# A change to a kernel

A Trainium2 kernel in raw Bass for eight cores. Each change is traced through the code before it is run; then its result is given, and at the end why.

## The inputs

From the reference program:

~~~python
kernel_name = 'mk_xattn_seq_d1_seqx_r8_f6de38'
~~~

The reference program's inputs, by name, type and shape, before any split over the cores:

~~~text
x: float32 [32, 56, 512]
ctx_4096: float32 [32, 1500, 512]
mask_BxS2_ik0: int32 [32, 1500]
L0_xattn_Wq: float32 [512, 512]
L0_xattn_bq: float32 [512]
L0_xattn_Wk: float32 [512, 512]
L0_xattn_bk: float32 [512]
L0_xattn_Wv: float32 [512, 512]
L0_xattn_bv: float32 [512]
L0_xattn_Wo: float32 [512, 512]
L0_xattn_bo: float32 [512]
L0_xattn_ln_g: float32 [512]
L0_xattn_ln_b: float32 [512]
~~~

## The kernel

This version passes the check below. Parts that the changes do not touch are left out, as marked.

~~~python
from contextlib import ExitStack
import concourse.bass as bass
from concourse import mybir
F32 = mybir.dt.float32
F32R = mybir.dt.float32r
I32 = mybir.dt.int32
ALU = mybir.AluOpType
ACT = mybir.ActivationFunctionType
AX = mybir.AxisListType
P = 128
B_ALL, L, S, D = 32, 56, 1500, 512
CORES = 8
B = B_ALL // CORES
NH, HD = 32, 16
KT = D // P
NG = 4
T = B * NG
SC = 125
NCH = S // SC
NP = 6
SP_ = S // NP
NQ = 3
SQ = S // NQ
NV = 3
NR = 3
DH = D // 2
NJ = 4
PW = 2 * L
HW = NJ * PW
NX = B * L
NT = 2
TR = NX // NT
SH = 4
NSH = NCH // SH
NPR = 6
KR = 96
EPS = 1e-5
MASKED = -3.0e38
FLOOR = -1.0e38
N_CONST = P + 4 + 3 * KT
def build_program(nc, ctxT, maskT, xT, x_rows, wqT, wkT, wvT, woT, constants, bo, ln_g, ln_b, out):
    with ExitStack() as ctx:
        def sb(name, shape, dt=F32):
            return ctx.enter_context(nc.sbuf_tensor(name + "_sb", shape, dt))
        def psum(name, shape):
            return ctx.enter_context(nc.psum_tensor(name, shape, F32))
        def sem(name):
            return ctx.enter_context(nc.semaphore(name))
        kk = sb("kk", [P, NJ, S], F32R)
        k_hi = sb("k_hi", [P, S], F32R)
        k_lo = sb("k_lo", [P, S], F32R)
        p_ring = sb("p_ring", [P, NPR, NCH, PW])
        v_sb = sb("v_sb", [P, NCH, D])
        q_nat = sb("q_nat", [P, 2, NG, B, L], F32R)
        q32 = sb("q32", [P, NG, NJ, L])
        qt = sb("qt", [P, 2, NJ, 2, L], F32R)
        p_sum = sb("p_sum", [P, 2, NJ, PW])
        m3 = sb("m3", [P, 2, 3], F32R)
        ident_r = sb("ident_r", [P, PW], F32R)
        o_rec = sb("o_rec", [P, L])
        o_odd = sb("o_odd", [P, L])
        att = sb("att", [P, NG, NX])
        ones = sb("ones", [P, 2, 32])
        const_sb = sb("const", [P, N_CONST])
        ident = const_sb[:, 0:P]
        head_mask = const_sb[:, P:P + 2]
        even_mask, odd_mask = const_sb[:, P + 2:P + 3], const_sb[:, P + 3:P + 4]
        bq_sb, bk_sb, bv_sb = (const_sb[:, at:at + KT] for at in range(P + 4, N_CONST, KT))
        eps = sb("eps", [P, 1])
        first_root = sb("first_root", [P, 1])
        stats = sb("stats", [P, NT, 6])
        mv = sb("mv", [P, NT, 2])
        std = sb("std", [P, NT])
        rstd = sb("rstd", [P, NT])
        nmean = sb("nmean", [P, 1])
        c_hi = sb("c_hi", [P, KT, S], F32R)
        c_lo = sb("c_lo", [P, KT, S], F32R)
        wk_hi = sb("wk_hi", [P, NG, KT, P], F32R)
        wk_lo = sb("wk_lo", [P, NG, KT, P], F32R)
        wv_hi = sb("wv_hi", [P, 2, KT, DH], F32R)
        wv_lo = sb("wv_lo", [P, 2, KT, DH], F32R)
        with ExitStack() as pieces:
            raw = pieces.enter_context(nc.sbuf_tensor("raw_sb", [P, NR, KT, SP_], F32))
# ... lines 84 to 86 left out
        stage = p_ring[:, :, :, :].rearrange("p r c n -> p (r c n)")
        x_raw = stage[:, 0:KT * NX].rearrange("p (k n) -> p k n", k=KT)
        at = KT * NX
        wq_raw = stage[:, at:at + KT * D].rearrange("p (k n) -> p k n", k=KT)
        at += KT * D
# ... lines 92 to 97 left out
        c_stage = v_flat[:, 6 * D:6 * D + NR * KT * SP_].rearrange("p (r k n) -> p r k n", r=NR, k=KT)
        q_raw = att
        q_flat = q_nat[:, :, :, :, :].rearrange("p s g b l -> p (s g b l)").bitcast(F32)
        wo_hi, wo_lo = (w[:, :, :, :].rearrange("p g k n -> p (g k n)").rearrange("p (g n) -> p g n", g=NG)
                        for w in (wk_hi, wk_lo))
        att_hi, att_lo = (w[:, 0].rearrange("p k n -> p (k n)")[:, 0:NG * NX].rearrange("p (g n) -> p g n", g=NG)
                          for w in (wv_hi, wv_lo))
        y = q_flat[:, 0:NT * D].rearrange("p (i n) -> p i n", i=NT)
# ... lines 106 to 108 left out
        ps_v = psum("ps_v", [P, 512])
        ps_rows = psum("ps_rows", [P, NQ, 512])
        ps_keys = [psum(f"ps_keys{i}", [P, 512]) for i in range(2)]
        ps_o = psum("ps_o", [P, 512])
        m_raw = ps_rows[:, 0, 504:506]
        q_banks = [ps_rows[:, 0], ps_rows[:, 1], ps_rows[:, 2], ps_keys[0]]
        out_banks = [ps_k, ps_v]
        wk_loaded = [sem(f"wk_loaded{i}") for i in range(2)]
# ... lines 117 to 147 left out
        q_lo_ready = sem("q_lo_ready")
        mask_ready = sem("mask_ready")
        qt_ready = sem("qt_ready")
        kproj_done = sem("kproj_done")
        k_hi_ready = sem("k_hi_ready")
        k_lo_ready = sem("k_lo_ready")
        vproj_done = sem("vproj_done")
        v_ready = sem("v_ready")
        rows_done = sem("rows_done")
        raw_max_ready = sem("raw_max_ready")
        max_hi_ready = sem("max_hi_ready")
        max_ready = sem("max_ready")
        max_turned = sem("max_turned")
        max_row_ready = sem("max_row_ready")
        keys_done = sem("keys_done")
        exp_done = sem("exp_done")
        sum_ready = sem("sum_ready")
        tree_step = sem("tree_step")
        tail_sum_ready = sem("tail_sum_ready")
        pv_done = sem("pv_done")
        rec_ready = sem("rec_ready")
        odd_ready = sem("odd_ready")
        even_ready = sem("even_ready")
        att_ready = sem("att_ready")
        wo_hi_ready = sem("wo_hi_ready")
        wo_lo_ready = sem("wo_lo_ready")
        att_hi_ready = sem("att_hi_ready")
        att_lo_ready = sem("att_lo_ready")
        xb_ready = sem("xb_ready")
        out_done = sem("out_done")
        y_ready = sem("y_ready")
        stats_ready = sem("stats_ready")
        mv_ready = sem("mv_ready")
        std_ready = sem("std_ready")
        rstd_ready = sem("rstd_ready")
        nmean_ready = sem("nmean_ready")
        yn_ready = sem("yn_ready")
        yg_ready = sem("yg_ready")
        y_first_ready = sem("y_first_ready")
        y_last_ready = sem("y_last_ready")
        LAST = T - 1
        LO_V = (0, 1, 3, 5)
        def piece(b, i):
            return c_stage[:, i - NR] if b == 0 and i >= NR else raw[:, i % NR]
        def piece_loaded(b, i):
            if b == 0:
                return (stage_loaded[i - NR], 16) if i >= NR else (raw_loaded[i], 16)
            return raw_loaded[i % NR], (2 * b + i // NR) * 16
        def low_split(b, i):
            if b == 0:
                if i in LO_V:
                    return c_lo_ready_v, LO_V.index(i) + 1
                return c_lo_ready, (2, 4).index(i) + 1
            return c_lo_ready, 2 + (b - 1) * NP + i + 1
        def parts(t):
            if t == 0:
                return ("k", 0), ("k", 1), ("v", 0), ("k", 2), ("v", 1), ("v", 2)
            return ("k", 0), ("k", 1), ("k", 2), ("v", 0), ("v", 1), ("v", 2)
        def part_bank(t, kind, i):
            return (ps_k, ps_v)[parts(t).index((kind, i)) % 2]
        def bank_taken(t, kind, i):
            n = parts(t).index((kind, i))
            if n < 2 and t == 0:
                return None
            u, (was, j) = (t, parts(t)[n - 2]) if n >= 2 else (t - 1, parts(t - 1)[n + 4])
            return (k_lo_ready, u * NQ + j + 1) if was == "k" else (v_ready, u * NV + j + 1)
        def last_sum(j, i):
            if (j, i) in ((2, 2), (3, 1)):
                return p_sum[0:SC, LAST % 2, j]
            return p_sum[0:SC, (LAST + 1) % 2, ((2, 0), (3, 0), (3, 2)).index((j, i))]
        def key_bank(n):
            return ps_keys[n % 2] if n < NJ * T * NSH - 1 else out_banks[0]
        block = ctx.enter_context(nc.Block())
        @block.sync
        def _(sp):
            def load_piece(b, i):
                if b:
                    before, j = (0, i) if b == 1 and i < NR else divmod(b * NP + i - NR, NP)
                    sp.wait_ge(c_hi_ready, before * NP + j + 1)
                    sp.wait_ge(*low_split(before, j))
                sp.dma_start(piece(b, i), ctxT[b, i]).then_inc(piece_loaded(b, i)[0], 16)
            def load_queries(b):
                sp.wait_ge(qt_ready, b * NG)
                for j in range(NJ):
                    for s, half in enumerate((0, 0, 1)):
                        sp.dma_start(q32[32 * s:32 * s + 32, :, j],
                                     q_nat[32 * j:32 * j + 32, half, :, b].bitcast(F32)).then_inc(q32_loaded, 16)
            def load_keys(t, j):
                sp.wait_ge(k_lo_ready, (t + 1) * NQ)
                if t:
                    sp.wait_ge(keys_done, ((t - 1) * NJ + j + 1) * NSH)
                rows = slice(32 * j, 32 * j + 32)
                sp.dma_start(kk[0:32, j].bitcast(F32), k_hi[rows].bitcast(F32)).then_inc(kk_loaded[j], 16)
                sp.dma_start(kk[32:64, j].bitcast(F32), k_lo[rows].bitcast(F32)).then_inc(kk_loaded[j], 16)
                sp.dma_start(kk[64:96, j].bitcast(F32), k_hi[rows].bitcast(F32)).then_inc(kk_loaded[j], 16)
                if t % NG == 0 and t:
                    mask_row(t // NG, j)
            def mask_row(b, j):
                sp.dma_start(kk[KR:KR + 1, j].bitcast(F32),
                             kk[100 + b:101 + b, 0].bitcast(F32)).then_inc(mask_row_loaded[j], 16)
# ... lines 248 to 272 left out
            for t in range(1, T):
                b, g = divmod(t, NG)
                if g == NG - 1 and b < B - 1:
                    load_queries(b + 1)
                    load_piece(b + 1, 3)
                    load_piece(b + 1, 4)
                load_keys(t, 0)
                load_keys(t, 1)
                if g == NG - 1 and b < B - 1:
                    load_piece(b + 1, 5)
                load_keys(t, 2)
                load_keys(t, 3)
                if g == 0 and b < B - 1:
                    sp.wait_ge(kk_loaded[NJ - 1], 48 * (t + 1))
                    for i in range(NR):
                        load_piece(b + 1, i)
                if t == (B - 1) * NG:
# ... lines 290 to 293 left out
                    sp.wait_ge(q32_loaded, (B - 1) * 12 * 16)
                    sp.dma_start(y[0:TR], x_rows.rearrange("(i p) n -> p i n", p=TR)).then_inc(x_in, 16)
                    sp.dma_start(g_out, ln_g.partition_broadcast(P)).then_inc(ln_loaded, 16)
            sp.wait_ge(qt_ready, T)
            sp.dma_start(b_out, ln_b.partition_broadcast(P)).then_inc(ln_loaded, 16)
            for i, ready in ((0, y_first_ready), (1, y_last_ready)):
                sp.wait_ge(ready, 1)
                sp.dma_start(out[i * TR:(i + 1) * TR], y[0:TR, i]).then_inc(out_stored, 16)
            sp.wait_ge(out_stored, 16 * NT)
        @block.tensor
        def _(pe):
            def project_q():
                pe.wait_ge(x_loaded, 16)
                pe.wait_ge(wq_loaded, 16)
                for g in range(NG):
                    for k in range(KT):
                        mm = nc.tensor.matmul(q_banks[g][:, 0:NX], wq_raw[:, k, g * P:(g + 1) * P],
                                              x_raw[:, k], start=(k == 0), stop=(k == KT - 1))
                    mm.then_inc(qproj_done, 1)
            def project_k(t, q, steps=range(KT)):
                b, g = divmod(t, NG)
# ... lines 315 to 330 left out
                if steps[-1] == KT - 1:
                    mm.then_inc(kproj_done, 1)
            def project_v(t, first, end):
                g = t % NG
                h = g // 2
                for step in range(first, end):
                    n, c, k = step // 8, step // 4 % 2, step % 4
                    if step % 8 == 0:
                        if t == 0 and n == 0:
                            pe.wait_ge(wv_lo_ready, 1)
                        if t == 2 and n == 0:
                            pe.wait_ge(wv_lo_last_ready, 1)
                        if bank_taken(t, "v", n):
                            pe.wait_ge(*bank_taken(t, "v", n))
                    at = ((g % 2) * 2 * NV + 2 * n + c) * SC
                    keys = slice(at, at + SC)
                    bank = part_bank(t, "v", n)[0:SC, c * DH:(c + 1) * DH]
                    hi, lo = c_hi[:, k, keys], c_lo[:, k, keys]
                    nc.tensor.matmul(bank, hi, wv_hi[:, h, k], start=(k == 0), stop=False)
                    nc.tensor.matmul(bank, hi, wv_lo[:, h, k], start=False, stop=False)
                    mm = nc.tensor.matmul(bank, lo, wv_hi[:, h, k], start=False, stop=(k == KT - 1))
                    if step % 8 == 7:
                        mm.then_inc(vproj_done, 1)
            def score_rows(u):
                t, j = divmod(u, NJ)
# ... lines 356 to 365 left out
                for c in range(NQ):
                    mm = nc.tensor.matmul(ps_rows[0:PW, c, 0:SQ], q, kk[0:KR + 1, j, c * SQ:(c + 1) * SQ],
                                          start=True, stop=True)
                mm.then_inc(rows_done, 1)
            def turn_max(u):
                pe.wait_ge(max_ready, u + 1)
                nc.tensor.matmul(ps_rows[0:3, 0, 0:PW], m3[0:PW, u % 2], ident_r[0:PW],
                                 start=True, stop=True).then_inc(max_turned, 1)
            def score_keys(u, i):
                t, j = divmod(u, NJ)
                n = u * NSH + i
                if i == 0:
                    pe.wait_ge(max_row_ready, u + 1)
                if n == NJ * T * NSH - 1:
                    pe.wait_ge(y_ready, 1)
                elif n >= 2:
                    pe.wait_ge(exp_done, n - 1)
                q = qt[0:KR + 3, t % 2, j].rearrange("p h l -> p (h l)")
                for c in range(SH):
                    at = (i * SH + c) * SC
                    mm = nc.tensor.matmul(key_bank(n)[0:SC, c * PW:(c + 1) * PW], kk[0:KR + 3, j, at:at + SC], q,
                                          start=True, stop=True)
                mm.then_inc(keys_done, 1)
            def times_v(t, i=None):
                g = t % NG
                if i is None:
                    pe.wait_ge(exp_done, (t + 1) * NJ * NSH)
                else:
                    pe.wait_ge(exp_done, ((t + 1) * NJ - 1) * NSH + i + 1)
                if i is None or i == 0:
                    if t:
                        pe.wait_ge(att_ready, t)
                    if g % 2 == 0:
                        pe.wait_ge(v_ready, (t + 2) * NV)
                    elif t == LAST:
                        pe.wait_ge(v_ready, T * NV)
                for c in range(NCH) if i is None else range(i * SH, (i + 1) * SH):
                    for j in range(NJ):
                        at = g * P + 32 * j
                        nc.tensor.matmul(
                            ps_o[32 * j:32 * j + 32, 0:PW], v_sb[0:SC, c, at:at + 32],
                            p_ring[0:SC, (t * NJ + j) % NPR, c],
                            start=(c == 0), stop=(c == NCH - 1), skip_group_check=True)
            def add_sums(j, sums, first=True, last=True):
                for h in range(2):
                    mm = nc.tensor.matmul(
                        ps_o[32 * j:32 * j + 32, PW:PW + L], ones[0:SC, h], sums[:, h * L:(h + 1) * L],
                        start=(first and h == 0), stop=(last and h == 1), skip_group_check=True)
                return mm
            def denominators(t):
                pe.wait_ge(sum_ready, (t + 1) * NJ)
                for j in range(NJ):
                    mm = add_sums(j, p_sum[0:SC, t % 2, j])
                mm.then_inc(pv_done, 1)
            def last_denominators_first():
                pe.wait_ge(tail_sum_ready, 4)
                pe.wait_ge(sum_ready, LAST * NJ + 1)
                add_sums(0, p_sum[0:SC, LAST % 2, 0])
                add_sums(1, p_sum[0:SC, LAST % 2, 1])
                add_sums(2, last_sum(2, 0), last=False)
                add_sums(3, last_sum(3, 0), last=False)
                add_sums(2, last_sum(2, 2), first=False)
            def last_denominators_rest():
                pe.wait_ge(sum_ready, LAST * NJ + 2)
                add_sums(3, last_sum(3, 1), first=False, last=False)
                pe.wait_ge(sum_ready, LAST * NJ + 3)
                add_sums(3, last_sum(3, 2), first=False).then_inc(pv_done, 1)
            def out_product(i, g):
                if i == 0 and g == 0:
                    pe.wait_ge(v_ready, T * NV - 1)
                if i == 1 and g == 0:
                    pe.wait_ge(v_ready, T * NV)
                bank, rows = out_banks[i][0:TR, :], slice(i * TR, (i + 1) * TR)
                if i == 1 and g == NG - 1:
                    pe.wait_ge(att_ready, T)
                    mm = nc.tensor.matmul(bank, att[:, g, rows], wo_out[:, g], start=False, stop=True)
                else:
                    if i == 0:
                        pe.wait_ge(wo_lo_ready, g + 1)
                    pe.wait_ge(att_lo_ready, 1 if i == 0 else g + 2)
                    nc.tensor.matmul(bank, att_hi[:, g, rows], wo_hi[:, g], start=(g == 0), stop=False)
                    nc.tensor.matmul(bank, att_hi[:, g, rows], wo_lo[:, g], start=False, stop=False)
                    mm = nc.tensor.matmul(bank, att_lo[:, g, rows], wo_hi[:, g], start=False, stop=(g == NG - 1))
                if g == NG - 1:
                    mm.then_inc(out_done, 1)
            def add_residual():
                pe.wait_ge(xb_ready, 1)
                nc.tensor.matmul(out_banks[1][0:TR, :], ident[0:TR, 0:TR], y[0:TR, 1], start=False, stop=False)
            def project_first_k(q):
                for i in (2 * q, 2 * q + 1):
# ... lines 456 to 459 left out
                bank = part_bank(0, "k", q)[:, 0:SQ]
                keys = slice(q * SQ, (q + 1) * SQ)
                for k in range(KT):
                    nc.tensor.matmul(bank, wk_hi[:, 0, k], c_hi[:, k, keys], start=(k == 0), stop=False)
                    nc.tensor.matmul(bank, wk_lo[:, 0, k], c_hi[:, k, keys], start=False, stop=False)
                for i in (2 * q, 2 * q + 1):
                    pe.wait_ge(*low_split(0, i))
                for k in range(KT):
                    mm = nc.tensor.matmul(bank, wk_hi[:, 0, k], c_lo[:, k, keys], start=False, stop=(k == KT - 1))
                mm.then_inc(kproj_done, 1)
            project_first_k(0)
            project_first_k(1)
# ... lines 472 to 613 left out
        def _(act):
            def split_hi(b, i):
                act.wait_ge(*piece_loaded(b, i))
                if b:
                    act.wait_ge(kproj_done, (b * NG - 1) * NQ + i // 2 + 1)
                    if i >= NV:
                        act.wait_ge(vproj_done, (b * NG - 1) * NV + i - NV + 1)
                nc.scalar.copy(c_hi[:, :, i * SP_:(i + 1) * SP_], piece(b, i)).then_inc(c_hi_ready, 1)
            def evict_k_hi(t, q):
                g = t % NG
                act.wait_ge(kproj_done, t * NQ + q + 1)
                if t and q == 0:
                    for j in range(NJ):
                        act.wait_ge(kk_loaded[j], 48 * t)
                nc.scalar.activation(k_hi[:, q * SQ:(q + 1) * SQ], part_bank(t, "k", q)[:, 0:SQ], ACT.Identity,
                                     bias=bk_sb[:, g:g + 1]).then_inc(k_hi_ready, 1)
            def evict_v(t, n):
                g = t % NG
                act.wait_ge(vproj_done, t * NV + n + 1)
                if t >= NG and g % 2 == 0 and n == 0:
                    act.wait_ge(pv_done, t - 2)
                if t == 0 and n == 1:
                    act.wait_ge(mask_loaded, 32)
                    for j in range(NJ):
                        act.wait_ge(mask_row_loaded[j], 16)
                if t == 1 and n == 0:
                    act.wait_ge(c_lo_ready, 2)
                    act.wait_ge(c_lo_ready_v, len(LO_V))
                c = (g % 2) * 2 * NV + 2 * n
                half = slice((g // 2) * DH, (g // 2 + 1) * DH)
                nc.scalar.copy(v_sb[0:SC, c:c + 2, half], part_bank(t, "v", n)[0:SC, :].rearrange(
                    "p (c n) -> p c n", c=2)).then_inc(v_ready, 1)
            def evict_max(u):
                t, j = divmod(u, NJ)
                act.wait_ge(max_turned, u + 1)
                nc.scalar.copy(qt[KR:KR + 3, t % 2, j], ps_rows[0:3, 0, 0:PW].rearrange(
                    "p (h l) -> p h l", h=2)).then_inc(max_row_ready, 1)
            def exps(u, parts_of_unit):
                if u >= NPR:
                    act.wait_ge(pv_done, (u - NPR) // NJ + 1)
                for i in parts_of_unit:
                    n = u * NSH + i
                    act.wait_ge(keys_done, n + 1)
                    nc.scalar.activation(p_ring[0:SC, u % NPR, i * SH:(i + 1) * SH],
                                         key_bank(n)[0:SC, 0:SH * PW].rearrange("p (c n) -> p c n", c=SH),
                                         ACT.Exp).then_inc(exp_done, 1)
            def split_wo_hi(g):
                if g == 0:
                    act.wait_ge(wo_loaded, 32)
                    act.wait_ge(kproj_done, T * NQ)
                nc.scalar.copy(wo_hi[:, g], wo_out[:, g]).then_inc(wo_hi_ready, 1)
            def split_att_hi(groups, rows, ready):
                act.wait_ge(att_ready, ready)
                nc.scalar.copy(att_hi[:, groups, rows], att[:, groups, rows]).then_inc(att_hi_ready, 1)
            AB, C = (0, 1), (2,)
            def split_wk_hi(i):
                groups = (slice(0, 1), slice(1, NG))[i]
                act.wait_ge(wk_loaded[i], 16)
                nc.scalar.copy(wk_hi[:, groups], wk_raw[:, groups]).then_inc(wk_hi_ready, 1)
            def split_wv_hi(h):
                act.wait_ge(wv_loaded[h], 16)
                nc.scalar.copy(wv_hi[:, h], wv_raw[:, h]).then_inc(wv_hi_ready, 1)
# ... lines 676 to 717 left out
            exps(3, AB)
            evict_v(1, 2)
            for t in range(2, LAST):
                b, g = divmod(t, NG)
                u = (t - 1) * NJ
                ahead = g == NG - 1 and b < B - 1
                evict_max(u)
                exps(u - 1, C)
# ... lines 726 to 742 left out
                exps(u + 2, AB)
                evict_v(t, 0)
                if ahead:
                    split_hi(b + 1, 3)
                evict_max(u + 3)
                exps(u + 2, C)
                exps(u + 3, AB)
                evict_v(t, 1)
                if ahead:
                    split_hi(b + 1, 4)
                evict_v(t, 2)
            u = (LAST - 1) * NJ
            evict_max(u)
# ... lines 756 to 763 left out
            evict_max(u + 2)
            exps(u + 1, C)
            exps(u + 2, AB)
            split_wo_hi(0)
            act.wait_ge(vproj_done, (T - 2) * NV)
            split_att_hi(slice(0, NG), slice(0, TR), 2 * NG)
            split_wo_hi(1)
            evict_max(u + 3)
            exps(u + 2, C)
            evict_v(LAST, 0)
            exps(u + 3, AB)
            split_wo_hi(2)
            split_wo_hi(3)
            for g in range(2):
                split_att_hi(g, slice(TR, NX), T - NG + g + 1)
            u = LAST * NJ
            evict_max(u)
            exps(u - 1, C)
            evict_v(LAST, 1)
            exps(u, AB)
            evict_max(u + 1)
            evict_v(LAST, 2)
            exps(u, C)
            exps(u + 1, AB)
            evict_max(u + 2)
            exps(u + 1, C)
            exps(u + 2, AB)
            split_att_hi(2, slice(TR, NX), T - 1)
            evict_max(u + 3)
            exps(u + 2, C)
            exps(u + 3, AB)
            exps(u + 3, C)
            act.wait_ge(consts_set, 1)
            nc.scalar.activation(first_root[:, :], eps[:, :], ACT.Sqrt)
            def root(i):
                act.wait_ge(mv_ready, i + 1)
                nc.scalar.activation(std[0:TR, i:i + 1], mv[0:TR, i, 1:2], ACT.Sqrt,
                                     bias=eps[0:TR, :]).then_inc(std_ready, 1)
            root(0)
            act.wait_ge(nmean_ready, 1)
            act.wait_ge(rstd_ready, 1)
            nc.scalar.activation(y[0:TR, 0], y[0:TR, 0], ACT.Identity, bias=nmean[0:TR, :],
                                 scale=rstd[0:TR, 0:1]).then_inc(yn_ready, 1)
            root(1)
        @block.vector
        def _(dve):
            def split_lo(i):
                dve.wait_ge(c_hi_ready, i + 1)
                keys = slice(i * SP_, (i + 1) * SP_)
                nc.vector.tensor_tensor(c_lo[:, :, keys], piece(0, i), c_hi[:, :, keys].bitcast(F32),
                                        ALU.subtract).then_inc(c_lo_ready_v, 1)
            def evict_k_lo(t, q):
                g = t % NG
                cols = slice(q * SQ, (q + 1) * SQ)
                dve.wait_ge(k_hi_ready, t * NQ + q + 1)
                nc.vector.scalar_tensor_tensor(
                    out=k_lo[:, cols], in0=part_bank(t, "k", q)[:, 0:SQ], scalar=bk_sb[:, g:g + 1],
                    in1=k_hi[:, cols].bitcast(F32), op0=ALU.add, op1=ALU.subtract).then_inc(k_lo_ready, 1)
            def row_max(u):
                m = m_raw[0:PW, u % 2:u % 2 + 1]
                hi = m3[0:PW, u % 2, 1:2]
                dve.wait_ge(rows_done, u + 1)
                nc.vector.tensor_reduce(m, ps_rows[0:PW, :, 0:SQ], AX.XY, ALU.max).then_inc(raw_max_ready, 1)
                dve.wait_ge(raw_max_ready, u + 1)
                nc.vector.tensor_scalar(hi, m, FLOOR, None, ALU.max).then_inc(max_hi_ready, 1)
                dve.wait_ge(max_hi_ready, u + 1)
                nc.vector.scalar_tensor_tensor(out=m3[0:PW, u % 2, 2:3], in0=m, scalar=FLOOR, in1=hi.bitcast(F32),
                                               op0=ALU.max, op1=ALU.subtract).then_inc(max_ready, 1)
            def chunk_sum(u):
                t, j = divmod(u, NJ)
                dve.wait_ge(exp_done, (u + 1) * NSH)
                if t >= 2 and j == 0:
                    dve.wait_ge(pv_done, t - 1)
                nc.vector.tensor_reduce(p_sum[0:SC, t % 2, j], p_ring[0:SC, u % NPR].rearrange("p c n -> p n c"),
                                        AX.X, ALU.add).then_inc(sum_ready, 1)
            def part_sum(j, i):
                u = LAST * NJ + j
                dve.wait_ge(exp_done, u * NSH + i + 1)
                if (j, i) == (3, 2):
                    dve.wait_ge(pv_done, LAST)
                nc.vector.tensor_reduce(last_sum(j, i), p_ring[0:SC, u % NPR, i * SH:(i + 1) * SH].rearrange("p c n -> p n c"),
                                        AX.X, ALU.add).then_inc(sum_ready, 1)
            def normalise(t):
                b, g = divmod(t, NG)
                dve.wait_ge(pv_done, t + 1)
                nc.vector.reciprocal(o_rec[:, :], ps_o[:, PW:PW + L]).then_inc(rec_ready, 1)
                dve.wait_ge(rec_ready, t + 1)
                nc.vector.scalar_tensor_tensor(
                    out=o_odd[:, :], in0=ps_o[:, L:PW], scalar=odd_mask, in1=o_rec[:, :],
                    op0=ALU.mult, op1=ALU.mult).then_inc(odd_ready, 1)
                nc.vector.scalar_tensor_tensor(
                    out=ps_o[:, 0:L], in0=ps_o[:, 0:L], scalar=even_mask, in1=o_rec[:, :],
                    op0=ALU.mult, op1=ALU.mult).then_inc(even_ready, 1)
                dve.wait_ge(odd_ready, t + 1)
                dve.wait_ge(even_ready, t + 1)
                nc.vector.scalar_tensor_tensor(
                    out=att[:, g, b * L:(b + 1) * L], in0=ps_o[:, 0:L], scalar=bv_sb[:, g:g + 1],
                    in1=o_odd[:, :], op0=ALU.add, op1=ALU.add).then_inc(att_ready, 1)
            def split_wk_lo(i):
                groups = (slice(0, 1), slice(1, NG))[i]
                dve.wait_ge(wk_hi_ready, i + 1)
                nc.vector.tensor_tensor(wk_lo[:, groups], wk_raw[:, groups], wk_hi[:, groups].bitcast(F32),
                                        ALU.subtract).then_inc(wk_lo_ready, 1)
            nc.vector.memset(ones[:, :, :], 0.0).then_inc(ones_cleared, 1)
            dve.wait_ge(ones_cleared, 1)
            for h in range(2):
                nc.vector.memset(ones[:, h, HD * h:HD * (h + 1)], 1.0)
            nc.vector.memset(eps[:, :], EPS)
            nc.vector.memset(m3[:, :, :].bitcast(F32), 1.0).then_inc(consts_set, 1)
            split_wk_lo(0)
            split_lo(0)
            split_lo(1)
            split_lo(3)
            dve.wait_ge(consts_loaded, 16)
            evict_k_lo(0, 0)
            dve.wait_ge(wv_hi_ready, 1)
            nc.vector.tensor_tensor(wv_lo[:, 0], wv_raw[:, 0], wv_hi[:, 0].bitcast(F32),
                                    ALU.subtract).then_inc(wv_lo_ready, 1)
            evict_k_lo(0, 1)
            split_lo(5)
            dve.wait_ge(mask_loaded, 16)
            nc.vector.tensor_scalar(mask_bias, mask_i, 0, MASKED, ALU.is_equal, ALU.mult).then_inc(mask_ready, 1)
            nc.vector.tensor_copy(ident_r[:, :], ident[:, 0:PW]).then_inc(ident_ready, 1)
            evict_k_lo(0, 2)
            split_wk_lo(1)
            for g in range(NG):
                dve.wait_ge(qproj_done, g + 1)
                nc.vector.tensor_scalar(q_raw[:, g], q_banks[g][:, 0:NX], bq_sb[:, g:g + 1], HD ** -0.5,
                                        ALU.add, ALU.mult).then_inc(q_raw_ready, 1)
            for g in range(NG):
                dve.wait_ge(q_hi_ready, g + 1)
# ... lines 895 to 941 left out
            def statistics(i, rows):
                nc.vector.bn_stats(stats[0:TR, i], rows).then_inc(stats_ready, 1)
                dve.wait_ge(stats_ready, i + 1)
                nc.vector.bn_aggr(mv[0:TR, i], stats[0:TR, i]).then_inc(mv_ready, 1)
            def root_inverse(i):
                dve.wait_ge(std_ready, i + 1)
                nc.vector.reciprocal(rstd[0:TR, i:i + 1], std[0:TR, i:i + 1]).then_inc(rstd_ready, 1)
            u = LAST * NJ
            row_max(u + 1)
# ... lines 951 to 955 left out
            dve.wait_ge(xb_ready, 1)
            nc.vector.tensor_tensor(y[0:TR, 0], out_banks[0][0:TR, :], y[0:TR, 0], ALU.add).then_inc(y_ready, 1)
            dve.wait_ge(y_ready, 1)
            statistics(0, y[0:TR, 0])
# ... lines 960 to 964 left out
            nc.vector.scalar_tensor_tensor(
                out=nmean[0:TR, :], in0=mv[0:TR, 0, 0:1], scalar=-1.0, in1=rstd[0:TR, 0:1],
                op0=ALU.mult, op1=ALU.mult).then_inc(nmean_ready, 1)
            normalise(LAST)
            dve.wait_ge(out_done, 2)
# ... lines 970 to 972 left out
            nc.vector.scalar_tensor_tensor(
                out=y[0:TR, 1], in0=out_banks[1][0:TR, :], scalar=mv[0:TR, 1, 0:1], in1=g_out[0:TR, :],
                op0=ALU.subtract, op1=ALU.mult).then_inc(yg_ready, 1)
            root_inverse(1)
            dve.wait_ge(rstd_ready, 2)
            dve.wait_ge(yg_ready, 1)
            nc.vector.scalar_tensor_tensor(
                out=y[0:TR, 1], in0=y[0:TR, 1], scalar=rstd[0:TR, 1:2], in1=b_out[0:TR, :],
                op0=ALU.mult, op1=ALU.add).then_inc(y_last_ready, 1)
        @block.gpsimd
        def _(pool):
            def split_lo(b, i):
                pool.wait_ge(c_hi_ready, b * NP + i + 1)
                keys = slice(i * SP_, (i + 1) * SP_)
                nc.gpsimd.tensor_tensor(c_lo[:, :, keys], piece(b, i), c_hi[:, :, keys].bitcast(F32),
                                        ALU.subtract).then_inc(c_lo_ready, 1)
            def query_blocks(t):
                b, g = divmod(t, NG)
                if b:
                    pool.wait_ge(q32_loaded, b * 12 * 16)
                else:
                    pool.wait_ge(q32_set_act, 6)
                    pool.wait_ge(q32_set_dve, 6)
                if t >= 2:
                    pool.wait_ge(keys_done, (t - 1) * NJ * NSH)
                nc.gpsimd.tensor_tensor(
                    qt[0:KR, t % 2], q32[0:KR, g].unsqueeze(2).to_broadcast([KR, NJ, 2, L]),
                    head_mask[0:KR].unsqueeze(1).unsqueeze(3).to_broadcast([KR, NJ, 2, L]),
                    ALU.mult).then_inc(qt_ready, 1)
            nc.gpsimd.memset(qt[KR:KR + 3, :, :, :, :].bitcast(F32), 1.0)
            nc.gpsimd.memset(kk[KR:KR + 3, :, :].bitcast(F32), -1.0).then_inc(rows_set, 1)
# ... lines 1004 to 1011 left out
            for t in range(1, T):
# ... lines 1013 to 1015 left out
                query_blocks(t)
                if g == NG - 1 and b < B - 1:
                    for i in range(NP - 1):
                        split_lo(b + 1, i)
            def split_wo_lo(g):
                pool.wait_ge(wo_hi_ready, g + 1)
                nc.gpsimd.tensor_tensor(wo_lo[:, g], wo_out[:, g], wo_hi[:, g].bitcast(F32),
                                        ALU.subtract).then_inc(wo_lo_ready, 1)
            def split_att_lo(groups, rows, ready):
                pool.wait_ge(att_hi_ready, ready)
                nc.gpsimd.tensor_tensor(att_lo[:, groups, rows], att[:, groups, rows],
                                        att_hi[:, groups, rows].bitcast(F32), ALU.subtract).then_inc(att_lo_ready, 1)
            split_wo_lo(0)
            split_att_lo(slice(0, NG), slice(0, TR), 1)
            for g in range(1, NG):
                split_wo_lo(g)
            for g in range(2):
                split_att_lo(g, slice(TR, NX), g + 2)
            pool.wait_ge(wo_loaded, 32)
            pool.wait_ge(x_in, 16)
            nc.gpsimd.tensor_tensor(y[0:TR], y[0:TR], bo_out[0:TR, :].unsqueeze(1).to_broadcast([TR, NT, D]),
                                    ALU.add).then_inc(xb_ready, 1)
            tree = v_sb[0:SC, 0:6, 0:PW]
            for j in range(2):
                u = LAST * NJ + j
                part = p_ring[0:SC, u % NPR]
                pool.wait_ge(exp_done, (u + 1) * NSH)
                if j == 0:
                    pool.wait_ge(pv_done, LAST - 1)
                else:
                    pool.wait_ge(tail_sum_ready, j)
                nc.gpsimd.tensor_tensor(tree, part[:, 0:6], part[:, 6:12], ALU.add).then_inc(tree_step, 1)
                pool.wait_ge(tree_step, 3 * j + 1)
                nc.gpsimd.tensor_tensor(tree[:, 0:3], tree[:, 0:3], tree[:, 3:6], ALU.add).then_inc(tree_step, 1)
                pool.wait_ge(tree_step, 3 * j + 2)
                nc.gpsimd.tensor_tensor(tree[:, 0], tree[:, 0], tree[:, 1], ALU.add).then_inc(tree_step, 1)
                pool.wait_ge(tree_step, 3 * j + 3)
                nc.gpsimd.tensor_tensor(p_sum[0:SC, LAST % 2, j], tree[:, 0], tree[:, 2],
                                        ALU.add).then_inc(tail_sum_ready, 1)
            split_att_lo(2, slice(TR, NX), 4)
            part = p_ring[0:SC, (LAST * NJ + 2) % NPR]
            pool.wait_ge(exp_done, (LAST * NJ + 2) * NSH + 2)
            pool.wait_ge(tail_sum_ready, 2)
            pool.wait_ge(pv_done, LAST)
            nc.gpsimd.tensor_tensor(tree[:, 0:4], part[:, 0:4], part[:, 4:8], ALU.add).then_inc(tree_step, 1)
            pool.wait_ge(tree_step, 7)
            nc.gpsimd.tensor_tensor(tree[:, 0:2], tree[:, 0:2], tree[:, 2:4], ALU.add).then_inc(tree_step, 1)
            pool.wait_ge(tree_step, 8)
            nc.gpsimd.tensor_tensor(last_sum(2, 0), tree[:, 0], tree[:, 1], ALU.add).then_inc(tail_sum_ready, 1)
            part = p_ring[0:SC, (LAST * NJ + 3) % NPR]
            pool.wait_ge(exp_done, (LAST * NJ + 3) * NSH + 1)
            pool.wait_ge(tail_sum_ready, 3)
            nc.gpsimd.tensor_tensor(tree[:, 0:2], part[:, 0:2], part[:, 2:4], ALU.add).then_inc(tree_step, 1)
            pool.wait_ge(tree_step, 9)
            nc.gpsimd.tensor_tensor(last_sum(3, 0), tree[:, 0], tree[:, 1], ALU.add).then_inc(tail_sum_ready, 1)
            pool.wait_ge(ln_loaded, 32)
            pool.wait_ge(yn_ready, 1)
            nc.gpsimd.tensor_tensor(y[0:TR, 0], y[0:TR, 0], g_out[0:TR, :], ALU.mult).then_inc(yn_ready, 1)
            pool.wait_ge(yn_ready, 2)
            nc.gpsimd.tensor_tensor(y[0:TR, 0], y[0:TR, 0], b_out[0:TR, :], ALU.add).then_inc(y_first_ready, 1)
def kernel(x, ctx_4096, mask_BxS2_ik0, L0_xattn_Wq, L0_xattn_bq, L0_xattn_Wk, L0_xattn_bk,
           L0_xattn_Wv, L0_xattn_bv, L0_xattn_Wo, L0_xattn_bo, L0_xattn_ln_g, L0_xattn_ln_b):
    import numpy as np
    import concourse.bacc as bacc
    from concourse.bass_utils import run_bass_kernel_spmd
    def c(a):
        return np.ascontiguousarray(a)
    def weight(w):
        return c(np.asarray(w).T.reshape(KT, P, D).transpose(1, 0, 2).reshape(P, KT * D))
    def column(v):
        return c(np.asarray(v).reshape(KT, P).T)
    x = np.asarray(x)
    context = np.asarray(ctx_4096)
    mask = np.asarray(mask_BxS2_ik0)
    rows = np.arange(P)
    head_mask = ((rows[:, None] // HD) % 2 == np.arange(2)[None, :]).astype(np.float32)
    shared = {
        "wqT": weight(L0_xattn_Wq), "woT": weight(L0_xattn_Wo),
# ... lines 1094 to 1100 left out
    for core in range(CORES):
        mine = slice(core * B, (core + 1) * B)
        in_maps.append({
            "ctxT": c(context[mine].reshape(B, NP, SP_, KT, P).transpose(0, 1, 4, 3, 2)),
            "maskT": c(mask[mine]),
            "xT": c(x[mine].reshape(NX, KT, P).transpose(2, 1, 0)),
            "x_rows": c(x[mine].reshape(NX, D)), **shared})
    nc = bacc.Bacc("TRN2", target_bir_lowering=False, num_devices=1)
    ap = {n: nc.dram_tensor(n, a.shape, mybir.dt.from_np(a.dtype), kind="ExternalInput").ap()
          for n, a in in_maps[0].items()}
    out = nc.dram_tensor("out", (NX, D), F32, kind="ExternalOutput").ap()
    build_program(nc, ap["ctxT"], ap["maskT"], ap["xT"], ap["x_rows"], ap["wqT"], ap["wkT"],
                  ap["wvT"], ap["woT"], ap["constants"], ap["bo"], ap["ln_g"], ap["ln_b"], out)
    r = run_bass_kernel_spmd(nc, in_maps, core_ids=list(range(CORES)))
    return np.concatenate([r.results[core]["out"].reshape(B, L, D) for core in range(CORES)])
~~~

## The check

Each version is built for the chip and then run in the instruction-level simulator with its race detector on. The run must end, and the outputs must be finite and agree with the reference within bounds. A version can fail by a data race, a semaphore race, a deadlock, NaN or inf, wrong values, a read of memory that it has not written, or a refusal by the build. The simulator fills memory that was never written with NaN and refuses most reads of bytes that still belong to an earlier tile.

## Change 1, to the kernel above

~~~diff
--- before.py
+++ after.py
@@ -58,6 +58,7 @@
         m3 = sb("m3", [P, 2, 3], F32R)
         ident_r = sb("ident_r", [P, PW], F32R)
         o_rec = sb("o_rec", [P, L])
+        o_both = sb("o_both", [P, L])
         o_odd = sb("o_odd", [P, L])
         att = sb("att", [P, NG, NX])
         ones = sb("ones", [P, 2, 32])
@@ -166,8 +167,10 @@
         tail_sum_ready = sem("tail_sum_ready")
         pv_done = sem("pv_done")
         rec_ready = sem("rec_ready")
+        products_done = sem("products_done")
+        both_ready = sem("both_ready")
+        biased_ready = sem("biased_ready")
         odd_ready = sem("odd_ready")
-        even_ready = sem("even_ready")
         att_ready = sem("att_ready")
         wo_hi_ready = sem("wo_hi_ready")
         wo_lo_ready = sem("wo_lo_ready")
@@ -402,10 +405,12 @@
                 for c in range(NCH) if i is None else range(i * SH, (i + 1) * SH):
                     for j in range(NJ):
                         at = g * P + 32 * j
-                        nc.tensor.matmul(
+                        mm = nc.tensor.matmul(
                             ps_o[32 * j:32 * j + 32, 0:PW], v_sb[0:SC, c, at:at + 32],
                             p_ring[0:SC, (t * NJ + j) % NPR, c],
                             start=(c == 0), stop=(c == NCH - 1), skip_group_check=True)
+                if t == LAST and i == NSH - 1:
+                    mm.then_inc(products_done, 1)
             def add_sums(j, sums, first=True, last=True):
                 for h in range(2):
                     mm = nc.tensor.matmul(
@@ -782,9 +787,9 @@
             evict_v(LAST, 1)
             exps(u, AB)
             evict_max(u + 1)
-            evict_v(LAST, 2)
             exps(u, C)
             exps(u + 1, AB)
+            evict_v(LAST, 2)
             evict_max(u + 2)
             exps(u + 1, C)
             exps(u + 2, AB)
@@ -845,20 +850,26 @@
                                         AX.X, ALU.add).then_inc(sum_ready, 1)
             def normalise(t):
                 b, g = divmod(t, NG)
-                dve.wait_ge(pv_done, t + 1)
+                if t == LAST:
+                    dve.wait_ge(products_done, 1)
+                else:
+                    dve.wait_ge(pv_done, t + 1)
+                nc.vector.tensor_scalar(o_odd[:, :], ps_o[:, L:PW], odd_mask, None, ALU.mult).then_inc(odd_ready, 1)
+                dve.wait_ge(odd_ready, t + 1)
+                nc.vector.scalar_tensor_tensor(
+                    out=o_both[:, :], in0=ps_o[:, 0:L], scalar=even_mask, in1=o_odd[:, :],
+                    op0=ALU.mult, op1=ALU.add).then_inc(both_ready, 1)
+                dve.wait_ge(both_ready, t + 1)
+                if t == LAST:
+                    dve.wait_ge(pv_done, T)
                 nc.vector.reciprocal(o_rec[:, :], ps_o[:, PW:PW + L]).then_inc(rec_ready, 1)
+                nc.vector.scalar_tensor_tensor(
+                    out=o_odd[:, :], in0=ps_o[:, PW:PW + L], scalar=bv_sb[:, g:g + 1], in1=o_both[:, :],
+                    op0=ALU.mult, op1=ALU.add).then_inc(biased_ready, 1)
+                dve.wait_ge(biased_ready, t + 1)
                 dve.wait_ge(rec_ready, t + 1)
-                nc.vector.scalar_tensor_tensor(
-                    out=o_odd[:, :], in0=ps_o[:, L:PW], scalar=odd_mask, in1=o_rec[:, :],
-                    op0=ALU.mult, op1=ALU.mult).then_inc(odd_ready, 1)
-                nc.vector.scalar_tensor_tensor(
-                    out=ps_o[:, 0:L], in0=ps_o[:, 0:L], scalar=even_mask, in1=o_rec[:, :],
-                    op0=ALU.mult, op1=ALU.mult).then_inc(even_ready, 1)
-                dve.wait_ge(odd_ready, t + 1)
-                dve.wait_ge(even_ready, t + 1)
-                nc.vector.scalar_tensor_tensor(
-                    out=att[:, g, b * L:(b + 1) * L], in0=ps_o[:, 0:L], scalar=bv_sb[:, g:g + 1],
-                    in1=o_odd[:, :], op0=ALU.add, op1=ALU.add).then_inc(att_ready, 1)
+                nc.vector.tensor_tensor(att[:, g, b * L:(b + 1) * L], o_odd[:, :], o_rec[:, :],
+                                        ALU.mult).then_inc(att_ready, 1)
             def split_wk_lo(i):
                 groups = (slice(0, 1), slice(1, NG))[i]
                 dve.wait_ge(wk_hi_ready, i + 1)
@@ -1052,7 +1063,6 @@
                 pool.wait_ge(tree_step, 3 * j + 3)
                 nc.gpsimd.tensor_tensor(p_sum[0:SC, LAST % 2, j], tree[:, 0], tree[:, 2],
                                         ALU.add).then_inc(tail_sum_ready, 1)
-            split_att_lo(2, slice(TR, NX), 4)
             part = p_ring[0:SC, (LAST * NJ + 2) % NPR]
             pool.wait_ge(exp_done, (LAST * NJ + 2) * NSH + 2)
             pool.wait_ge(tail_sum_ready, 2)
@@ -1068,6 +1078,7 @@
             nc.gpsimd.tensor_tensor(tree[:, 0:2], part[:, 0:2], part[:, 2:4], ALU.add).then_inc(tree_step, 1)
             pool.wait_ge(tree_step, 9)
             nc.gpsimd.tensor_tensor(last_sum(3, 0), tree[:, 0], tree[:, 1], ALU.add).then_inc(tail_sum_ready, 1)
+            split_att_lo(2, slice(TR, NX), 4)
             pool.wait_ge(ln_loaded, 32)
             pool.wait_ge(yn_ready, 1)
             nc.gpsimd.tensor_tensor(y[0:TR, 0], y[0:TR, 0], g_out[0:TR, :], ALU.mult).then_inc(yn_ready, 1)
~~~

### Trace

1. The diff, in order.
 - A new SBUF tile `o_both` [P, 56] F32.
 - New semaphores `products_done`, `both_ready`, `biased_ready`; `even_ready` goes.
 - `times_v` increments `products_done` on its last matmul when `t == LAST and i == NSH - 1`. Bank `ps_o`.
 - ACT: `evict_v(LAST, 2)` moves behind `exps(u, C)` and `exps(u + 1, AB)`. `v_sb`, `v_ready`.
 - `normalise` is rewritten: `ps_o`, `o_odd`, `o_both`, `o_rec`, `att`, with a different first wait at LAST.
 - Pool: `split_att_lo(2, ...)` moves behind `last_sum(3, 0)`. `att_lo`, `att_lo_ready`, `tail_sum_ready`.

2. Space for `o_both`: does it fit? Bytes per partition:
 - kk 24000, k_hi and k_lo 12000, p_ring 32256, v_sb 24576: 92832.
 - q_nat 7168, q32, qt and p_sum 3584 each: 110752.
 - m3 24, ident_r 448, o_rec and o_odd 448, att 3584: 115256.
 - ones 256, const 576, the small statistics tiles 92: 116180.
 - c_hi and c_lo 48000, the four weight splits 32768, raw 12000: 208948.
 - `o_both` adds 224: 209172 against about 212992 (208 KiB in the Trainium skill's SBUF page). Some 3.8 KB is left for padding and anything in the omitted lines. The printed part fits.

3. Semaphores: a net two more; the list stays far below 256. `even_ready` had its only printed increment and wait in `normalise`, and both went. `products_done` has one increment, since only `times_v(LAST, 2)` meets the condition (NSH = 12 // 4 = 3), and one wait for 1. `odd_ready`, `both_ready`, `biased_ready` and `rec_ready` each rise once per t and are waited at t + 1. No wait can be met by another increment.

4. Arithmetic. Before: att = even·rec + bv + odd·rec. Now `o_both` = ps_o[:, 0:L]·even_mask + ps_o[:, L:PW]·odd_mask; `o_odd` = den·bv + o_both; att = o_odd·rec. That is (o + den·bv)/den = o/den + bv. Equal up to rounding, so wrong values do not come from the formula.

5. Operands. `tensor_scalar` reads PSUM and writes SBUF. Each `scalar_tensor_tensor` has one PSUM tensor (`ps_o`) and one SBUF tensor (`o_odd` or `o_both`). At most one tensor input from PSUM is kept. All start at partition 0. Legal.

6. Hazards on the tiles inside one `normalise(t)`, t < 15. `o_both` reads `o_odd` after `odd_ready >= t + 1`. The second write of `o_odd` comes after `both_ready >= t + 1`, so the reader has finished. The last multiply waits both `biased_ready` and `rec_ready`. Every read follows a wait on its writer.

7. Hazards across trips. Does trip t + 1 overwrite `o_odd` while the multiply of trip t still reads it? Trip 1 waits `pv_done >= 2`; PE reaches that after `times_v(1)`, which waits `att_ready >= 1`. Trip 7 needs `att_ready >= 7` the same way. At LAST, `products_done` follows `times_v(15, 0)` with `pe.wait_ge(att_ready, t)`, t = 15. The same chain covers `o_both` and `o_rec`. And `ps_o` is rewritten by `times_v(t + 1)` only after the multiply, which waited on both `ps_o` readers. Closed for t < LAST.

8. `normalise(15)` and the bank `ps_o`. It is declared `psum("ps_o", [P, 512])`: 2048 bytes, one bank. Columns 0:112 hold products and 112:168 the denominators. Previously DVE began at `pv_done >= 16`. Now it begins at `products_done >= 1`, the completion of the last product matmul. What does PE do next? `pv_done` for LAST is incremented only by `last_denominators_rest`, `add_sums(3, last_sum(3, 2), first=False).then_inc(pv_done, 1)`.

9. Can that call come before `times_v(15, 2)`? The PE call order is in the omitted lines. However, the passing `normalise(15)` read columns 0:112 with only `dve.wait_ge(pv_done, t + 1)` before it. Matmuls complete in program order, so that wait covers the products only if `last_denominators_rest` stands after `times_v(15, 2)`. The diff does not move either call. So after `products_done` PE still runs both `add_sums(3, ...)` groups, four matmuls into `ps_o[96:128, 112:168]`.

10. Does anything order those four matmuls against the two new DVE reads? PE waits `sum_ready >= 15*4 + 2 = 62` and then 63. The 63rd comes from `part_sum(3, 2)` on DVE, which must stand before `normalise(15)`, since that function itself waits `pv_done >= 16` in its middle. Thus after `part_sum(3, 2)` DVE goes on to `tensor_scalar(o_odd, ps_o[:, L:PW], ...)` once `products_done` is 1, while PE goes on to the denominators once `sum_ready` is 63. The wait `dve.wait_ge(pv_done, T)` stands behind both reads, and PE waits on neither `odd_ready` nor `both_ready`. Nothing orders them in either direction.

11. Does it matter that the columns are disjoint? DVE reads columns 56:112 and then 0:56 on all 128 partitions, including quadrant 3 (96 to 127); PE writes 112:168 in quadrant 3. Same bank, same quadrant, two engines. The Trainium skill's PSUM page says this raises `PSUM_COLLISION` even for disjoint columns, and that the guard must go by bank and quadrant. The byte ranges do not overlap, but the bank rule is broken: a finding.

12. ACT move. `v_ready` 48 now arrives after `exps(61, AB)`. `times_v(15, 0)` needs it together with `exp_done` of unit 63, later in any case. `out_product(1, 0)` also needs 48; if PE placed it before `score_keys(61, 1)` there would be a cycle. That PE order is left out, so nothing is concluded. Its bank is `ps_v` (index 5 of `parts`), whose next users wait for `v_ready`.

13. Pool move. `last_sum(3, 0)` no longer waits behind `att_hi_ready >= 4`, and `split_att_lo(2)` now follows `exp_done >= 63*3 + 1 = 190`. The consumer is `out_product(1, 2)` through `att_lo_ready >= 4`. A cycle needs that call before `score_keys(63, 0)`, again unseen. `att_lo` group 2 is disjoint from `tree` and `p_sum`.

14. Weighing. The tile hazards, arithmetic and operands close. The two moved blocks show no cycle in the printed lines. The remaining fault is the unordered use of bank `ps_o` at LAST: new DVE reads beside PE's denominator matmuls, possible on every run because the order is missing by construction. The forecast is a PSUM bank conflict reported as a race.

Verdict before the run: it fails with a data race (chance of passing: 20 in 100).

### Result

The version failed with a data race.

~~~text
PsumBankConflict: PSUM bank conflict (core 0): DVE READ(ps_o) and the earlier PE WRITE(ps_o) both use PSUM bank 7, partitions 96-127, and nothing orders them: the earlier instruction is PE instruction #3688 and engine DVE is only synchronized with PE instructions through #3684.
Prior Instruction I-4959 :  PE Matmult out=[dt.float32@ps_o_set+49264:[[512, 32], [1, 56]]] in=[dt.float32@p_sum_sb_set+280:[[896, 125], [1, 56]], dt.float32@ones_sb_set+32:[[64, 125], [1, 32]]] start_tensor_calc=False stop_tensor_calc=True tile_size=(128, 32) tile_position=(0, 96)  update:S[pv_done]++1
Current Instruction I-6819 : DVE TensorScalarPtr wait:S[products_done]>=1 out=[dt.float32@o_odd_sb_set:[[56, 128], [1, 56]]] in=[dt.float32@ps_o_set+56:[[512, 128], [1, 56]], dt.float32@const_sb_set+131:[[144, 128], [1, 1]]] op0=AluOpType.mult reverse0=False op1=AluOpType.bypass reverse1=False apply_transpose=False is_tensor_scalar_addr=False is_scalar_tensor_tensor=False is_tensor_tensor_scan=False negate_second_output=False  update:S[odd_ready]++1
~~~

## Trying a fix

Steps 8 to 11 found this. Offset 49264 is 96·512 + 112, `p_sum` offset 280 is `last_sum(3, 2)`, and #3685 to #3688 match the four matmuls of `last_denominators_rest`. PE must wait for `both_ready`, after both early reads; an earlier `pv_done` wait would undo the overlap.

~~~diff
--- before.py
+++ after.py
@@ -432,4 +432,5 @@
                 add_sums(2, last_sum(2, 2), first=False)
             def last_denominators_rest():
+                pe.wait_ge(both_ready, T)
                 pe.wait_ge(sum_ready, LAST * NJ + 2)
                 add_sums(3, last_sum(3, 1), first=False, last=False)
~~~

`both_ready` reaches 16 only after both product reads of bank `ps_o`, so the four matmuls follow them, and `pv_done` orders the later denominator reads. A cycle would need `products_done` or the 63rd `sum_ready` behind the new wait; the numbers #3684 and #3688 place the products first, and the sums precede `normalise(LAST)`. No space or semaphore is added. The moved ACT and Pool blocks remain a small risk in left-out orders. Chance of passing: 88 in 100.

The patched version passed the check.

The patched version passed: the wait cures the fault in the checked program, and it was not run on a chip. It gives up the overlap of `last_denominators_rest` with the two product reads; the early start on `products_done` stays. "PE must wait for `both_ready`" is too strong, since denominators in a bank apart from `ps_o` would also keep the engines apart. That the sums precede `normalise(LAST)` is inferred from the printed waits, since the calls themselves stand in left-out lines.

## Why change 1 failed

The deciding rule, in the message and on the Trainium skill's PSUM page, is that two engines must be ordered by bank and quadrant, not by address. Before the change, DVE waited for `pv_done` before any read of `ps_o`. On a chip, accesses that overlap in time raise `PSUM_COLLISION` and colliding reads mostly return wrong data, by the PSUM page; not run.

The trace in hindsight. The forecast was right, and steps 8 to 11 decided it. Step 7 says the multiply "waited on both `ps_o` readers", but the new `normalise` has four readers of `ps_o` (two of products, two of denominators). The multiply waits directly on the last two and covers the others through the chain of waits, so its conclusion stands. Step 2's total, 209172 bytes, recounts. Steps 9 and 10 infer, from the printed waits, the order of PE and DVE calls that stand in left-out lines; the message and the passing run fit it. The cycles left open in steps 12 and 13 did not occur: the patched version leaves both moved blocks in place and passes.

To carry over. When a PSUM read is moved ahead of a wait because its own columns are complete, check whether another engine may still read or write any column of that bank in the same 32-partition quadrant with no wait that orders the two accesses.
